# A change to a kernel

A Trainium2 kernel in raw Bass. Each change is traced through the code before it is run; then its result is given, and at the end why.

## The inputs

The reference program's inputs, by name, type and shape:

~~~text
x: float32 [8, 128, 64, 64]
L0_conv_w_theta: float32 [64, 128]
L0_conv_w_phi: float32 [64, 128]
L0_conv_w_g: float32 [64, 128]
L0_conv_w_last: float32 [128, 64]
L1_conv_conv_w: float32 [64, 128, 3, 3]
L1_conv_bn1_g: float32 [64]
L1_conv_bn1_b: float32 [64]
L1_conv_bn1_m: float32 [64]
L1_conv_bn1_v: float32 [64]
L1_conv_cg1_w: float32 [4, 64, 1, 1]
L1_conv_cg1_b: float32 [4]
L1_conv_cgbn_g: float32 [4]
L1_conv_cgbn_b: float32 [4]
L1_conv_cgbn_m: float32 [4]
L1_conv_cgbn_v: float32 [4]
L1_conv_cg2_w: float32 [64, 4, 1, 1]
L1_conv_cg2_b: float32 [64]
L1_conv_tau: float32 [8, 1, 1]
L2_conv_w: float32 [128, 128, 3, 3]
L2_conv_b_conv: float32 [128]
L2_conv_bias: float32 [128]
L2_conv_up_filter: float32 [12]
L2_conv_down_filter: float32 [12]
L3_conv_qkv_w: float32 [384, 128]
L3_conv_o1_w: float32 [128, 128]
L3_conv_o2_w: float32 [128, 128]
L3_conv_kln_w: float32 [8, 1, 16]
L3_conv_kln_b: float32 [8, 1, 16]
L3_conv_vln_w: float32 [8, 1, 16]
L3_conv_vln_b: float32 [8, 1, 16]
~~~

## The kernel

This version passes the check below. Parts that the changes do not touch are left out, as marked.

~~~python
import concourse.bass as bass
from concourse import mybir
from contextlib import ExitStack
import numpy as np
B, C, H, W = 8, 128, 64, 64
N = H * W
CB = 64
BW = 512
ROW_STEP = 28
LEAD = 6
PAD_STEPS = (5, 8, 11, 14, 17, 20, 25)
ZW = C + 2
NB = N // BW
MC = N // 128
Z_STEPS, SCALE_STEPS, BACK_STEP, ADD_STEP = (5, 9), (7, 11), 13, 15
NS, NPH, NPL = 3, 6, 4
DIRECT = (MC // 2 - 1, MC - 1)
ADDS = MC - 3
TAPS = 9
MID = 4
# ... lines 21 to 28 stand in the diff
HU = 2 * HC + 6
HK = HU // 2
NR = HU - 128
WR = (128 - 12) // 2 + 1
RC = 12
# ... lines 34 to 44 stand in the diff
TG = 7
NT, ND = -(-H // TG), -(-CR // TG)
GS = 13
SETUP = 12
# ... lines 49 to 54 stand in the diff
    return ap.unsqueeze(dim).broadcast_to(shape)
def build(nc, T, out):
    f32, f32r = mybir.dt.float32, mybir.dt.float32r
    ALU, ACT, AX = mybir.AluOpType, mybir.ActivationFunctionType, mybir.AxisListType
    ctx = ExitStack()
    with ctx:
# ... lines 61 to 66 left out
        X = sb("X", [C, N])
        Xi = X[:, :].rearrange("p (h w) -> p h w", h=H)
        ident = sb("ident", [128, 128])
# ... lines 70 to 72 left out
        w1s = sb("w1s", [C, TAPS, 2 * CB], f32r)
# ... lines 74 to 79 left out
        hdft, wdft, iwdft, ihdft = sb("hdft", [128, 2 * KH]), sb("wdft", [128, 128]), sb("iwdft", [128, 128]), sb("ihdft", [128, W])
# ... lines 81 to 83 left out
        b3, upm, dnm = sb("b3", [C, 3]), sb("upm", [HC, HU]), sb("dnm", [HK, 2, DW])
        upH, upL = sb("upH", [128, HU], f32r), sb("upL", [128, HU], f32r)
        upf = sb("upf", [C, 12])
        dnw = sb("dnw", [128, W])
        dnr = sb("dnr", [RC * NR, RC, W - WR])
        wkvc, wkm = sb("wkvc", [C, 2 * C]), sb("wkm", [C, 2 * HEADS])
# ... lines 90 to 95 left out
        def place(name, at, shape, dt=f32):
            size = -(-int(np.prod(shape[1:])) * 4 // 64) * 64
            assert at + size <= ARENA, name
            return nc.alloc_sbuf_tensor_at(name, shape, dt, offset=arena_at + at), at + size
        ThH, at = place("ThH", 0, [128, N], f32r)
        PhS, at = place("PhS", at, [128, N], f32r)
        ThL, at = place("ThL", at, [CB + 2, N], f32r)
        PhA, at = place("PhA", at, [CB + 2, N], f32r)
        gA, at = place("gA", at, [128, MC, 2 * CB + 1], f32r)
        PH, at = place("PH", at, [128, NPH, BW], f32r)
        PL, at = place("PL", at, [128, NPL, BW], f32r)
        sumA, at = place("sumA", at, [128, 2, BW])
        sumB, at = place("sumB", at, [128, BW])
        YH, at = place("YH", at, [128, BW])
        YL, at = place("YL", at, [128, BW])
        rec, at = place("rec", at, [128, 4])
        Zs, at = place("Zs", at, [128, 4, C])
        mx8, at = place("mx8", at, [128, 2, 4, NB])
        mxHL, at = place("mxHL", at, [128, 4, 2])
# ... lines 115 to 122 stand in the diff
        F1, at = place("F1", at, [128, CR, H])
        T1, at = place("T1", at, [128, KH, CR])
        FF, at = place("FF", at, [128, KH, CB])
        FFh, at = place("FFh", at, [128, 2, CB])
        SG, at = place("SG", at, [128, KH, CB])
        RG, at = place("RG", at, [128, KH * H])
# ... lines 129 to 134 stand in the diff
        XhL, at = place("XhL", at, [HC, HC, C], f32r)
        Xc, ax = place("Xc", at, [128, HC * HC])
        Z, at = place("Z", at, [HK, 2, W, C])
        XrH, ax = place("XrH", ax, [128, C, NR], f32r)
        XrL, ax = place("XrL", ax, [128, C, NR], f32r)
# ... lines 140 to 152 stand in the diff
        rs3, at = place("rs3", at, [128, 4, 32])
        uu, at = place("uu", pads_at, [128, 2, BW])
        tt, at = place("tt", at, [128, 2, BW])
        oo, at = place("oo", at, [128, 2, BW])
        w1, at = place("w1", 0, [C, TAPS, CB])
        w3, at = place("w3", at, [C, TAPS, C])
        wkv, at = place("wkv", at, [C, 2 * C])
        bank = [ctx.enter_context(nc.psum_tensor(f"bank{i}", [128, BW], f32)) for i in range(8)]
        psT = (bank[2], bank[3], bank[6], bank[7])
# ... lines 162 to 173 left out
        xr_padded, xg_padded = sem("xr_padded"), sem("xg_padded")
        mx_step, rec_ready, gh_done = sem("mx_step"), sem("rec_ready"), sem("gh_done")
        names = """setup zero1 p1H_done p1L_done c1_ready c1_moved c1_summed f_done tr_ready tr_act tr_dve
            gram_ready gram_step ffh_done ht_ready ht_act ht_dve wt_ready wt_act r_ready r_done sg_ready sg_done cg_used
            of_ready sq_done sqs_ready root_done xa_done il_ready il_act il_dve ik_ready abs_done xb_done
# ... lines 179 to 192 left out
        def plain(engine):
            engine.nop(nofuse=True)
# ... lines 195 to 200 left out
        def _(sp):
            for dst, name in weights:
                sp.dma_start(dst[tuple([slice(None)] * len(T[name].shape))], T[name]).then_inc(w_in, 16)
            for k in range(NB):
                sp.dma_start(X[:, k * BW:(k + 1) * BW], x_v[0, :, k * BW:(k + 1) * BW]).then_inc(x_in[k], 16)
            def finish(b, more):
                for k in range(NB):
# ... lines 208 to 210 left out
                    if more:
                        sp.wait_ge(t_done, b * NB + (k + 1) + START)
                        sp.dma_start(X[:, ck], x_v[b + 1, :, ck]).then_inc(x_in[k], 16)
# ... lines 214 to 236 left out
        def _(pe):
            def keep_warm(to, n):
                for _ in range(n):
                    pe.matmul(to[:, :], w3H[:, 0, :], w3H[:, 0:4, :], start=True, stop=True)
# ... lines 241 to 308 left out
            def one(b, j, par):
                g = b * NB + j
                for i in range(MC):
                    T = j * MC + i
# ... lines 313 to 327 left out
                    if not is_last(j):
                        to, s = ahead(T + LEAD)
# ... lines 330 to 340 left out
            def conv1(b):
                for r in range(NB):
# ... lines 343 to 353 left out
                    for t in range(TAPS):
                        ky, kx = divmod(t, 3)
# ... lines 356 to 360 left out
            def spectra(b):
# ... lines 362 to 401 left out
                for k in range(KH):
                    half = FFh[:, k // 32, :] if k % 32 == 0 else FF[:, k, :]
                    last = pe.matmul(bank[4][0:CB, 0:CB], FF[:, k, :], half, start=k == 0, stop=k == KH - 1)
                last.then_inc(gram_ready, 1)
            def channel_attention(b):
                pe.wait_ge(gram_step, b * GS + 13)
                for r in range(NB):
                    if r >= 2:
                        pe.wait_ge(sq_done, b * NB + (r - 1))
                    pe.matmul(bank[2 + r % 2][:, :], att[:, :], Fc[:, r * BW:(r + 1) * BW], start=True, stop=True).then_inc(of_ready, 1)
# ... lines 412 to 419 left out
            def gates(b):
                pe.wait_ge(cg_used, (b + 1) * 5)
                for q in range(16):
# ... lines 423 to 427 left out
                    if q == 6:
                        pe.wait_ge(gram_step, b * GS + 5)
                        plain(pe)
                        pe.matmul(bank[4][0:CB, CB:2 * CB], gram[:, :], dmat[:, :], start=True, stop=True).then_inc(gram_step, 1)
                    if q == 12:
                        pe.wait_ge(gram_step, b * GS + 11)
                        plain(pe)
                        pe.matmul(bank[4][0:CB, 2 * CB:3 * CB], aexp[:, :], ident[0:CB, 0:CB], start=True, stop=True).then_inc(gram_step, 1)
            def inverse(b):
                pe.wait_ge(il_act, (b + 1) * 8)
                pe.wait_ge(il_dve, (b + 1) * 8)
                for q in range(8):
                    if q >= 2:
                        pe.wait_ge(abs_done, b * 8 + (q - 1))
                    for s in range(8):
# ... lines 443 to 482 stand in the diff
                def down(g):
                    pe.wait_ge(ry_done, b * NRG + (g + 1))
                    if g >= 2:
# ... lines 486 to 502 stand in the diff
                    pe.wait_ge(s1_done, G - 1 + START)
                    for c in range(2):
                        ps = bank[s][0:HC, c * HU:(c + 1) * HU]
                        pe.matmul(ps, XgH[:, s, c, :], upH[:, :], start=True, stop=False)
                        pe.matmul(ps, XgH[:, s, c, :], upL[:, :], start=False, stop=False)
                        last = pe.matmul(ps, XgL[:, s, c, :], upH[:, :], start=False, stop=True)
                    last.then_inc(s1_ready, 1)
                def up_columns(G, s):
                    pe.wait_ge(s1_done, G + 1 + START)
                    pe.wait_ge(y_done, G - 1 + START)
                    ps = bank[2 + 2 * s][:, 0:2 * HU]
                    pe.matmul(ps, upH[:, 0:128], S1H[:, s, :], start=True, stop=False)
                    pe.matmul(ps, upH[:, 0:128], S1L[:, s, :], start=False, stop=False)
                    pe.matmul(ps, upL[:, 0:128], S1H[:, s, :], start=False, stop=True).then_inc(s2_ready, 1)
                def down_columns(G, s):
                    pe.wait_ge(y_done, G + 1 + START)
                    pe.wait_ge(z_done, G - 1 + START)
                    for c in range(2):
                        for h in range(2):
                            last = pe.matmul(bank[6 + s][0:HK, (c * 2 + h) * W:(c * 2 + h + 1) * W],
                                             Yt[:, s, c * HU + h * HK:c * HU + (h + 1) * HK], dnw[:, :], start=True, stop=True)
                    last.then_inc(s3_ready, 1)
                G0 = b * NGR
# ... lines 526 to 531 stand in the diff
                        up_rows(G + 2, s)
                        up_columns(G + 1, 1 - s)
                        down_columns(G, s)
                up_columns(G0 + (NGR - 1), 1)
                down_columns(G0 + (NGR - 2), 0)
                down_columns(G0 + (NGR - 1), 1)
            def down_rows(b, p):
                if p == 0:
                    keep_warm(bank[2], 4)
                    pe.wait_ge(z_done, (b + 1) * NGR + START)
                if p == 7:
                    pe.wait_ge(z_added, b + 1)
                if p >= 2:
                    pe.wait_ge((s4_act, s4_dve)[p % 2], b * 4 + p // 2)
# ... lines 546 to 561 stand in the diff
                    for s in range(2):
                        for h in range(2):
                            last = pe.matmul(bank[4 + h][0:CH + 1, 0:CH + 1], kvn[:, q % 2, 4 * s + 2 * h, :], kvn[:, q % 2, 4 * s + 2 * h + 1, :],
# ... lines 565 to 568 left out
                for q in range(NG3 + 3):
# ... lines 570 to 575 left out
                    if q >= NG3 - 1:
                        keep_warm(bank[1], 2)
                keep_warm(bank[2], 2)
# ... lines 579 to 582 left out
                keep_warm(bank[2], 2)
# ... lines 584 to 592 left out
                keep_warm(bank[2], 2)
                pe.wait_ge(mi_done, b + 1)
                pe.matmul(bank[0][:, C:2 * C], MI[:, :], o1t[:, :], start=True, stop=True).then_inc(gt_ready, 1)
            def mlp(b):
# ... lines 597 to 601 left out
                keep_warm(bank[2], 2)
                pe.wait_ge(gt_done, b + 1)
                for k in range(NB):
                    if k >= 2:
                        pe.wait_ge(u_done, b * NB + (k - 1))
                    pe.matmul(bank[k % 2][:, :], GTm[:, :], X[:, k * BW:(k + 1) * BW], start=True, stop=True).then_inc(u_ready, 1)
# ... lines 608 to 610 left out
            def layers(b):
                conv1(b)
                spectra(b)
                gates(b)
# ... lines 615 to 622 stand in the diff
            pe.wait_ge(w_in, 16 * len(weights))
            pe.wait_ge(consts, 1)
            pe.wait_ge(setup, SETUP)
            with pe.Fori(0, B) as b:
# ... lines 627 to 629 left out
                plain(pe)
                keep_warm(bank[0], 6)
# ... lines 632 to 641 left out
                keep_warm(psYL, 4)
# ... lines 643 to 645 left out
        def _(act):
            def prep(b):
                for k in range(NB):
                    ck = slice(k * BW, (k + 1) * BW)
                    act.wait_ge(th_ready, b * NB + (k + 1))
                    act.activation(ThH[:, ck], bank[k % 2][:, :], ACT.Copy).then_inc(thH_done, 1)
                    act.wait_ge(ph_ready, b * NB + (k + 1))
                    act.activation(PhS[:, ck], bank[(2, 5)[k % 2]][:, :], ACT.Copy).then_inc(phH_done, 1)
                    act.wait_ge(g_ready, b * NB + (k + 1))
                    act.activation(gA[:, 4 * k:4 * k + 4, 1:CB + 1], bank[6 + k % 2][:, 0:4 * CB].rearrange("p (s k) -> p s k", s=4), ACT.Copy).then_inc(gh_done, 1)
            def row(g, blk):
                act.wait_ge(row_ready, g + 1)
                act.activation(ThL[CB:CB + 2, blk], psZ[CB:CB + 2, :], ACT.Copy).then_inc(row_written, 1)
            def padded1(b, k):
                act.wait_ge(zero1, b + 1)
                act.wait_ge(x1_done, b * NB + (k + 1) + START)
                act.activation(PH1[:, DIL + 8 * k:DIL + 8 * k + 8, DIL:DIL + W], Xi[:, 8 * k:8 * k + 8, :], ACT.Copy).then_inc(p1H_done, 1)
            def save_high(g, j):
# ... lines 664 to 666 left out
                act.activation(YH[:, :], psYH[:, :], ACT.Copy).then_inc(yH_saved, 1)
            def one(b, j, par):
                g = b * NB + j
                for i in range(MC):
                    T = j * MC + i
# ... lines 672 to 682 left out
                    act.activation(PH[:, T % NPH, :], psS[T % NS][:, :], ACT.Copy).then_inc(ph_done, 1)
# ... lines 684 to 687 left out
            def layer1(b):
                def feature(r):
                    act.wait_ge(c1_summed, b * NB + (r + 1))
                    act.activation(Fc[0:CB, r * BW:(r + 1) * BW], c1s[:, r % 2, :], ACT.Gelu, bias=bn1b[:, :], scale=bn1s[:, :]).then_inc(f_done, 1)
                for r in range(NB):
                    act.wait_ge(c1_ready, b * NB + (r + 1))
                    act.activation(c1t[:, r % 2, :], bank[r % 2][CB:128, :], ACT.Copy).then_inc(c1_moved, 1)
# ... lines 695 to 700 left out
                for q in range(0, NT, 2):
                    h0, h1 = TG * q, min(TG * q + TG, H)
                    act.wait_ge(tr_ready, b * NT + (q + 1))
                    act.activation(F1[0:W, :, h0:h1], bank[2 + q % 2][0:W, 0:(h1 - h0) * CR].rearrange("p (h c) -> p c h", c=CR), ACT.Copy).then_inc(tr_act, 1)
# ... lines 705 to 710 left out
                for q in range(5):
                    k0, k1 = 8 * q, min(8 * q + 8, KH)
                    act.wait_ge(r_ready, b * 5 + (q + 1))
                    act.activation(RG[0:MID, k0 * H:k1 * H], bank[2 + q % 2][0:MID, 0:(k1 - k0) * H], ACT.Gelu, bias=cgb[:, :], scale=cgs[:, :]).then_inc(r_done, 1)
                for q in range(5):
                    k0, k1 = 8 * q, min(8 * q + 8, KH)
                    act.wait_ge(wt_ready, b * 5 + (q + 1))
                    act.activation(FF[:, k0:k1, :], bank[q % 2][:, 0:(k1 - k0) * CB].rearrange("p (k c) -> p k c", c=CB), ACT.Copy).then_inc(wt_act, 1)
# ... lines 719 to 724 left out
                for q in range(0, 16, 2):
# ... lines 726 to 729 left out
                    if q == 0:
                        act.wait_ge(gram_step, b * GS + 2)
                        act.activation(den[:, 0:1], gdiag[:, 0:1], ACT.Sqrt, scale=2.0, bias=eps6[0:CB, :]).then_inc(gram_step, 1)
                    if q == 8:
                        act.wait_ge(gram_step, b * GS + 8)
                        act.activation(aexp[:, :], alog[:, :], ACT.Exp, bias=amax[:, 0:1], accum_out=asum[:, 0:1]).then_inc(gram_step, 1)
# ... lines 736 to 748 left out
                def padded2(q):
                    act.wait_ge(xb_done, b * 8 + (q + 1))
                    act.activation(PH2[:, 2 + 8 * q:10 + 8 * q, 2:2 + W], Xi[:, 8 * q:8 * q + 8, :], ACT.Copy).then_inc(p2H_done, 1)
                act.wait_ge(zero2, b + 1)
                act.wait_ge(xa_done, (b + 1) * 8)
                for q in range(8):
                    act.wait_ge(ik_ready, b * 8 + (q + 1))
                    if q >= 2:
                        act.wait_ge(xb_done, b * 8 + (q - 1))
                    act.activation(absv[CB:128, q % 2, :], bank[2 + q % 2][CB:128, :], ACT.Abs).then_inc(abs_done, 1)
                    if q >= 1:
# ... lines 760 to 779 stand in the diff
                def relus(G, s):
                    act.wait_ge(s2_ready, G + 1)
                    act.wait_ge(y_done, G - 1 + START)
                    act.activation(Rl[:, s, :], bank[2 + 2 * s][:, 0:2 * HU], ACT.Relu, scale=0.8 * GAIN).then_inc(relu_done, 1)
# ... lines 784 to 794 left out
            def layer3(b):
                def deviations(q):
                    act.wait_ge(ss_done, b * NG3 + (q + 1))
# ... lines 798 to 805 stand in the diff
                        resampled(q // 2 + 2)
                    act.wait_ge(tok_ready, b * NG3 + (q + 1))
                    if q >= 2:
                        act.wait_ge(ss_done, b * NG3 + (q - 1))
                    act.activation(sq3[:, q % 2, :], psT[q % 4][:, :], ACT.Square).then_inc(sq3_done, 1)
# ... lines 811 to 827 left out
            act.activation(bn1s[:, :], bn[:, 3:4], ACT.Sqrt, bias=eps5[0:CB, :]).then_inc(setup, 1)
            act.activation(cgs[:, :], cgp[:, 4:5], ACT.Sqrt, bias=eps5[0:MID, :]).then_inc(setup, 1)
# ... lines 830 to 838 left out
        def _(v):
            def prep(b):
                for k in range(NB):
# ... lines 842 to 846 left out
                    v.tensor_tensor(ThL[0:CB, ck], bank[k % 2][0:CB, :], ThH[0:CB, ck].bitcast(f32), ALU.subtract).then_inc(thL_done, 1)
# ... lines 848 to 851 left out
                    v.tensor_tensor(PhS[CB:128, ck], bank[(2, 5)[k % 2]][CB:128, :], PhS[CB:128, ck].bitcast(f32), ALU.subtract).then_inc(phL_done, 1)
                    v.wait_ge(gh_done, b * NB + (k + 1))
                    v.tensor_tensor(gA[:, 4 * k:4 * k + 4, CB + 1:2 * CB + 1], bank[6 + k % 2][:, 0:4 * CB].rearrange("p (s k) -> p s k", s=4),
                                    gA[:, 4 * k:4 * k + 4, 1:CB + 1].bitcast(f32), ALU.subtract).then_inc(g_done, 1)
                for s in range(MC - 4, MC):
                    maximum(b, 0, s)
            def maximum(b, j, s):
                k, t = divmod(s, 4)
                v.wait_ge(a_ready, b * (2 * NB * MC) + (2 * (j * MC + s + 1) + START))
                v.reduce_max(mx8[:, j % 2, t, k:k + 1], psA[s % 2][:, :], AX.X).then_inc(a_used, 1)
            def maxima(b, j):
                v.wait_ge(a_used, b * (NB * MC) + (j + 1) * MC)
                v.reduce_max(psZ[:, 0:4], mx8[:, j % 2, :, :], AX.X)
                v.reduce_max(mxHL[:, :, 0].bitcast(f32r), mx8[:, j % 2, :, :], AX.X).then_inc(mx_step, 1)
                v.wait_ge(mx_step, b * NB + (j + 1))
                v.tensor_tensor(mxHL[:, :, 1], psZ[:, 0:4], mxHL[:, :, 0], ALU.subtract).then_inc(mx_ready, 1)
            def padded1(b, k):
                v.wait_ge(p1H_done, b * NB + (k + 1))
                r = slice(DIL + 8 * k, DIL + 8 * k + 8)
                v.tensor_tensor(PL1[:, r, DIL:DIL + W], Xi[:, 8 * k:8 * k + 8, :], PH1[:, r, DIL:DIL + W].bitcast(f32), ALU.subtract).then_inc(p1L_done, 1)
            def scaled(b, j, half):
                v.wait_ge(z_ready, b * (2 * NB) + (2 * j + half + 1))
# ... lines 874 to 877 left out
            def add(b, j):
# ... lines 879 to 883 left out
            def one(b, j, par):
                for i in range(MC):
                    T = j * MC + i
# ... lines 887 to 892 left out
                    to, s = ahead(T + LEAD - 1)
# ... lines 894 to 905 left out
            def layer1(b):
# ... lines 907 to 918 left out
                for q in range(1, NT, 2):
                    h0, h1 = TG * q, min(TG * q + TG, H)
                    v.wait_ge(tr_ready, b * NT + (q + 1))
                    v.tensor_copy(F1[0:W, :, h0:h1], bank[2 + q % 2][0:W, 0:(h1 - h0) * CR].rearrange("p (h c) -> p c h", c=CR)).then_inc(tr_dve, 1)
# ... lines 923 to 930 left out
                for q in range(5):
                    k0, k1 = 8 * q, min(8 * q + 8, KH)
                    v.wait_ge(sg_done, b * 5 + (q + 1))
                    v.tensor_tensor(GT[:, k0:k1, :], FF[:, k0:k1, :], SG[:, k0:k1, :], ALU.mult).then_inc(cg_used, 1)
# ... lines 935 to 950 left out
                v.tensor_scalar(rden[:, 1:2], rden[:, 0:1], tauc[:, 0:1], 2.0, ALU.mult, ALU.mult).then_inc(gram_step, 1)
# ... lines 952 to 954 left out
                v.scalar_tensor_tensor(out=alog[:, :], in0=bank[4][0:CB, CB:2 * CB], scalar=rden[:, 1:2], in1=headneg[:, :], op0=ALU.mult, op1=ALU.add).then_inc(gram_step, 1)
                v.wait_ge(gram_step, b * GS + 7)
                v.tensor_reduce(amax[:, 0:1], alog[:, :], AX.X, ALU.max, negate=True).then_inc(gram_step, 1)
# ... lines 958 to 961 left out
                v.tensor_scalar(aexp[:, :], aexp[:, :], asum[:, 1:2], None, ALU.mult).then_inc(gram_step, 1)
# ... lines 963 to 967 left out
                for r in range(NB):
                    v.wait_ge(root_done, b * NB + (r + 1))
                    ck = slice(r * BW, (r + 1) * BW)
                    v.tensor_tensor(X[0:CB, ck], X[0:CB, ck], rtv[:, r % 2, :], ALU.add).then_inc(xa_done, 1)
                def padded2(q):
                    v.wait_ge(p2H_done, b * 8 + (q + 1))
                    r = slice(2 + 8 * q, 10 + 8 * q)
                    v.tensor_tensor(PL2[:, r, 2:2 + W], Xi[:, 8 * q:8 * q + 8, :], PH2[:, r, 2:2 + W].bitcast(f32), ALU.subtract).then_inc(p2L_done, 1)
                for q in range(8):
                    v.wait_ge(abs_done, b * 8 + (q + 1))
                    xs = X[CB:128, q * BW:(q + 1) * BW]
                    v.tensor_tensor(xs, xs, absv[CB:128, q % 2, :], ALU.add).then_inc(xb_done, 1)
                    if q >= 1:
# ... lines 981 to 1022 stand in the diff
                    v.scalar_tensor_tensor(out=Yt[:, s, :], in0=bank[2 + 2 * s][:, 0:2 * HU], scalar=0.2 * GAIN, in1=Rl[:, s, :],
                                           op0=ALU.mult, op1=ALU.add).then_inc(y_done, 1)
                def keep(G, s, c):
                    v.wait_ge(s3_ready, G + 1 + START)
                    v.tensor_copy(Z[:, :, :, c], bank[6 + s][0:HK, 0:4 * W].rearrange("p (c q w) -> p q w c", c=2, q=2)).then_inc(z_done, 1)
                def rest(G, s):
                    v.wait_ge(s1h_done, G + 1)
                    v.tensor_tensor(S1L[0:HC, s, :], bank[s][0:HC, 0:2 * HU], S1H[0:HC, s, :].bitcast(f32), ALU.subtract).then_inc(s1_done, 1)
# ... lines 1031 to 1042 left out
                keep(G0 + (NGR - 2), 0, slice(C - 4, C - 2))
                keep(G0 + (NGR - 1), 1, slice(C - 2, C))
                v.wait_ge(z_done, (b + 1) * NGR + START)
                v.tensor_tensor(Z[:, :, WR:W, :], Z[:, :, WR:W, :], Zr[:, :, :, :], ALU.add).then_inc(z_added, 1)
# ... lines 1047 to 1054 stand in the diff
                        resampled((q - 2) // 2 + 3)
                    if q < NG3:
                        v.wait_ge(sq3_done, b * NG3 + (q + 1))
                        v.reduce_sum(ss3[:, q % 4, :], sq3[:, q % 2, :].rearrange("p (g d) -> p g d", d=HD), AX.X).then_inc(ss_done, 1)
# ... lines 1059 to 1061 left out
                    if q >= 2:
# ... lines 1063 to 1066 left out
                        v.tensor_tensor(kvn[:, p % 2, :, 0:CH].rearrange("p a (g d) -> p a g d", d=HD),
                                        psT[p % 4][:, :].rearrange("p (a g d) -> p a g d", g=HG, d=HD),
                                        rep(rs3[:, p % 4, :].rearrange("p (a g) -> p a g", g=HG), 3, HD), ALU.mult).then_inc(kvn_done, 1)
# ... lines 1070 to 1082 left out
                v.tensor_tensor(MI[:, :], bank[0][:, 0:C], ident[:, :], ALU.add).then_inc(mi_done, 1)
                v.wait_ge(gt_ready, b + 1)
                v.tensor_copy(GTm[:, :], bank[0][:, C:2 * C]).then_inc(gt_done, 1)
                for k in range(NB):
                    v.wait_ge(o2_ready, b * NB + (k + 1))
                    v.wait_ge(o_done, b * NB + max(k - 1, 0) + START)
                    v.tensor_tensor(tt[:, k % 2, :], bank[6 + k % 2][:, :], X[:, k * BW:(k + 1) * BW], ALU.add).then_inc(t_done, 1)
# ... lines 1090 to 1098 left out
            v.tensor_tensor(rden[0:MID, 0:1], cgp[:, 0:1], cgp[:, 3:4], ALU.subtract).then_inc(setup, 1)
            v.wait_ge(setup, 6)
            v.tensor_tensor(amax[:, 0:1], bn[:, 2:3], bn1s[:, :], ALU.mult)
            v.tensor_tensor(amax[0:MID, 1:2], rden[0:MID, 0:1], cgs[:, :], ALU.mult).then_inc(setup, 1)
# ... lines 1103 to 1111 left out
            v.tensor_copy(upH[0:HC, :], upm[:, :]).then_inc(ups, 1)
# ... lines 1113 to 1121 left out
            v.reduce_sum(wkm[:, :], wkv[:, :].rearrange("p (g d) -> p g d", d=HD), AX.X).then_inc(setup, 1)
# ... lines 1123 to 1139 left out
        def _(pool):
# ... lines 1141 to 1148 left out
            def sums(b, j, par):
                g = b * NB + j
                for i in range(2, MC):
                    if i in DIRECT:
                        continue
                    T = j * MC + i
                    to = sumB[:, :] if i % 2 else sumA[:, par, :]
                    of = PH[:, (T - 2) % NPH, :].bitcast(f32) if i < 4 else to
# ... lines 1157 to 1164 left out
                    pool.tensor_tensor(to, of, PH[:, T % NPH, :].bitcast(f32), ALU.add).then_inc(sum_step, 1)
                pool.wait_ge(sum_step, g * ADDS + (ADDS - 1))
                plain(pool)
                pool.tensor_tensor(sumA[:, par, :], sumA[:, par, :], sumB[:, :], ALU.add).then_inc(sum_step, 1)
            with pool.Fori(0, B) as b:
# ... lines 1170 to 1175 left out
                for k in range(NB):
# ... lines 1177 to 1180 left out
                    if k == 3:
                        for q in range(2):
                            pool.wait_ge(out_sem[q], b * (NB // 2) * 16 + START)
                        plain(pool)
# ... lines 1185 to 1189 left out
                plain(pool)
                pool.memset(Fc[CB:128, :], 0.0)
                pool.memset(F1[H:128, :, :], 0.0)
# ... lines 1193 to 1195 left out
                plain(pool)
# ... lines 1197 to 1199 left out
                plain(pool)
# ... lines 1201 to 1203 left out
                plain(pool)
                zeros((PH2, PL2), 2, zero2)
                pool.wait_ge(xb_done, (b + 1) * 8)
# ... lines 1207 to 1214 stand in the diff
                pool.wait_ge(xg_padded, b + 1)
                pool.wait_ge(xt_dve, (b + 1) * XT)
                plain(pool)
                with pool.Fori(0, NGR // 2) as j:
                    for s in range(2):
                        pool.wait_ge(s1_ready, b * NGR + j * 2 + (s - 1) + START)
                        plain(pool)
                        pool.tensor_copy(XgH[0:HC, s, :, :], XhH[:, :, bass.ds((j * 2 + s) * 2, 2)].rearrange("p w c -> p c w")).then_inc(xg_done, 1)
                        pool.tensor_copy(XgL[0:HC, s, :, :], XhL[:, :, bass.ds((j * 2 + s) * 2, 2)].rearrange("p w c -> p c w")).then_inc(xg_done, 1)
def host(inp):
# ... lines 1225 to 1236 left out
    z["ident"] = np.eye(128, dtype=np.float32)
    g = lambda n: np.asarray(inp[n])
    z["w1"] = g("L1_conv_conv_w").reshape(CB, C, TAPS).transpose(1, 2, 0)
# ... lines 1240 to 1261 left out
    up = np.zeros((HC, HU), np.float32)
# ... lines 1263 to 1283 left out
    for name, part in (("lnk", "k"), ("lnv", "v")):
        w, bias = [g(f"L3_conv_{part}ln_{n}").reshape(2, CH) for n in "wb"]
# ... lines 1286 to 1288 left out
def kernel(**inputs):
# ... lines 1290 to 1294 left out
    T = {k: nc.dram_tensor(k, v.shape, _mybir.dt.float32, kind="ExternalInput").ap() for k, v in arrays.items()}
# ... lines 1296 to 1299 left out
~~~

## The check

Each version is built for the chip and then run in the instruction-level simulator with its race detector on. The run must end, and the outputs must be finite and agree with the reference within bounds. A version can fail by a data race, a semaphore race, a deadlock, NaN or inf, wrong values, a read of memory that it has not written, or a refusal by the build. The simulator fills memory that was never written with NaN and refuses most reads of bytes that still belong to an earlier tile. The race detector takes semaphore waits and drains, with what follows from them, as order. Queue order serves between TensorE's matmuls and transposes, except in the row-tile case below; on another engine it does not order a compute instruction's write after an earlier compute instruction's read, whatever the distance. It also counts as data races, when nothing orders them, two engines on one PSUM bank and 32-partition quadrant, reads included; two matmuls from different row tiles of one tiling mode into one bank and quadrant; and two Pool instructions in which different Q7 cores both read or both write the same 16 partitions, the cores being counted from each operand's start partition. A wait on an engine's compute instruction covers its earlier compute instructions. Most reads of SBUF or PSUM bytes last written under another tensor's name are refused, padding included.

## Change 1, to the kernel above

~~~diff
--- before.py
+++ after.py
@@ -21,8 +21,7 @@
 CR = CB + MID
 KH = W // 2 + 1
 DIL = 3
-XT = 20
-FIR = 36
+FIR = 12
 HP1 = H + 2 * DIL
 HP2 = H + 4
 HC = H + 2
@@ -34,11 +33,15 @@
 NRG = -(-C // RC)
 CROWS = 6
 NR2 = HC // CROWS
+CONV_ORDER = [0, 1, NR2 - 1, *range(2, NR2 - 1)]
+TG3 = CROWS // 2
+FIR_AT, XR_AT, PAST_AT = 3, 4, 5
+XR = 3
+XT = 2 * NR2 + XR
 HEADS, HD = 8, 16
 EPS_BN = 1e-5
 GAIN = float(np.sqrt(2.0))
 NG3 = N // 256
-ORDER = [0, 4, 1, 5, 2, 6, 3, 7]
 CH, HG = C // 2, 4
 DW = 2 * H
 NGR = C // 2
@@ -49,6 +52,13 @@
 START = 4
 def chans(g):
     return min(RC, C - RC * g)
+def turned(e, half):
+    return 2 * e + half + (XR if e >= XR_AT else 0)
+def conv_rows(e, half):
+    return CROWS * CONV_ORDER[e] + TG3 * half
+def past_round(e, third):
+    g = 3 * (e - PAST_AT) + third
+    return g if 0 <= g < NRG + 2 else None
 def rep(ap, dim, n):
     shape = list(ap.unsqueeze(dim).shape)
     shape[dim] = n
@@ -115,8 +125,6 @@
         pads_at = at
         PH1, at = place("PH1", pads_at, [128, HP1, HP1], f32r)
         PL1, _ = place("PL1", at, [128, HP1, HP1], f32r)
-        PH2, at = place("PH2", pads_at, [128, HP2, HP2], f32r)
-        PL2, _ = place("PL2", at, [128, HP2, HP2], f32r)
         c1t, at = place("c1t", 0, [CB, 2, BW])
         c1s, at = place("c1s", at, [CB, 2, BW])
         Fc, at = place("Fc", at, [128, N])
@@ -129,6 +137,8 @@
         GT, at = place("GT", at, [128, KH, CB])
         U, at = place("U", at, [128, H, CB])
         absv, at = place("absv", at, [128, 2, BW])
+        PH2, at = place("PH2", at, [128, HP2, HP2], f32r)
+        PL2, small_at = place("PL2", at, [128, HP2, HP2], f32r)
         sqv, at = place("sqv", 0, [128, 2, BW])
         rtv, at = place("rtv", at, [CB, 2, BW])
         XhH, at = place("XhH", 0, [HC, HC, C], f32r)
@@ -140,13 +150,13 @@
         Xcr, ax = place("Xcr", ax, [C, HC, NR // 2, 2])
         RlR, ax = place("RlR", ax, [RC * NR, 2, HU])
         YtR, ax = place("YtR", ax, [RC * NR, 2, HU])
+        Zr, at = place("Zr", small_at, [HK, 2, W - WR, C])
         XgH, at = place("XgH", at, [128, 2, 2, HC], f32r)
         XgL, at = place("XgL", at, [128, 2, 2, HC], f32r)
         S1H, at = place("S1H", at, [128, 2, 2 * HU], f32r)
         S1L, at = place("S1L", at, [128, 2, 2 * HU], f32r)
         Rl, at = place("Rl", at, [128, 2, 2 * HU])
         Yt, at = place("Yt", at, [128, 2, 2 * HU])
-        Zr, at = place("Zr", at, [HK, 2, W - WR, C])
         sq3, at = place("sq3", 0, [128, 2, BW])
         ss3, at = place("ss3", at, [128, 4, 32])
         sd3, at = place("sd3", at, [128, 4, 32])
@@ -443,40 +453,56 @@
                         last = pe.matmul(bank[2 + q % 2][CB:128, s * W:(s + 1) * W], U[:, 8 * q + s, :], ihdft[:, :], start=True, stop=True)
                     last.then_inc(ik_ready, 1)
             def conv2(b):
-                for r in range(NR2):
+                for e, r in enumerate(CONV_ORDER):
                     pe.wait_ge(p2H_done, b * NB + min((CROWS * r + CROWS - 1) // 8 + 1, NB))
                     pe.wait_ge(p2L_done, b * NB + min((CROWS * r + CROWS - 1) // 8 + 1, NB))
-                    if r >= 2:
-                        pe.wait_ge(c2_done, b * NR2 + (r - 1))
+                    if e >= 2:
+                        pe.wait_ge(c2_done, b * NR2 + (e - 1))
                     n = 0
                     for t in range(TAPS):
                         ky, kx = divmod(t, 3)
                         for wt, part in ((w3H, PH2), (w3H, PL2), (w3L, PH2)):
-                            last = pe.matmul(bank[r % 2][:, 0:CROWS * HC], wt[:, t, :], part[:, CROWS * r + ky:CROWS * r + ky + CROWS, kx:kx + HC],
+                            last = pe.matmul(bank[e % 2][:, 0:CROWS * HC], wt[:, t, :], part[:, CROWS * r + ky:CROWS * r + ky + CROWS, kx:kx + HC],
                                              start=n == 0, stop=n == 3 * TAPS - 1)
                             n += 1
-                    last.then_inc(c2_ready, 1)
-            def rows_first(b):
-                pe.wait_ge(c2_done, (b + 1) * NR2)
-                for q in range(17):
-                    if q >= 4:
-                        pe.wait_ge(xt_dve, b * XT + (q - 3))
-                    for s in range(min(4, HC - 4 * q)):
-                        last = pe.transpose(bank[2 + q % 4][0:HC, s * C:(s + 1) * C], Xc[:, 4 * q + s::HC], ident[:, :])
+                        if t == TAPS - 1:
+                            last.then_inc(c2_ready, 1)
+                            if e == XR_AT:
+                                turn_last(b)
+                        if t % 3 == 2:
+                            if e >= 1 and t < TAPS - 1:
+                                turn(b, e - 1, t // 3)
+                            past(b, past_round(e, t // 3))
+                turn(b, NR2 - 1, 0)
+                turn(b, NR2 - 1, 1)
+                keep_warm(bank[0], 6)
+            def turn(b, e, half):
+                q = turned(e, half)
+                pe.wait_ge(c2_done, b * NR2 + (e + 1))
+                if q >= 4:
+                    pe.wait_ge(xt_dve, b * XT + (q - 3))
+                for s in range(TG3):
+                    row = conv_rows(e, half) + s
+                    last = pe.transpose(bank[2 + q % 4][0:HC, s * C:(s + 1) * C], Xc[:, row * HC:(row + 1) * HC], ident[:, :])
+                last.then_inc(xt_ready, 1)
+            def turn_last(b):
+                rows_ = Xcr[:, :, :, :].rearrange("p w m k -> p (w m k)")
+                pe.wait_ge(fir_step, (b + 1) * FIR)
+                for k in range(XR):
+                    q = 2 * XR_AT + k
+                    pe.wait_ge(xt_dve, b * XT + (q - 3))
+                    for s in range(min(4, NR - 4 * k)):
+                        last = pe.transpose(bank[2 + q % 4][0:HC, s * C:(s + 1) * C], rows_[:, 4 * k + s::NR], ident[:, :])
                     last.then_inc(xt_ready, 1)
-                columns_ = Xcr[:, :, :, :].rearrange("p h m k -> p (h m k)")
-                pe.wait_ge(fir_step, (b + 1) * FIR)
-                for q in range(17, XT):
-                    pe.wait_ge(xt_dve, b * XT + (q - 3))
-                    for s in range(min(4, NR - 4 * (q - 17))):
-                        last = pe.transpose(bank[2 + q % 4][0:HC, s * C:(s + 1) * C], columns_[:, 4 * (q - 17) + s::NR], ident[:, :])
-                    last.then_inc(xt_ready, 1)
-            def past(b):
-                def up(g):
+            def past(b, g):
+                def up():
+                    if g == 0:
+                        pe.wait_ge(xt_dve, b * XT + (2 * XR_AT + XR))
+                        pe.wait_ge(abs_done, (b + 1) * 8)
                     if g >= 2:
                         pe.wait_ge(ry_done, b * NRG + (g - 1))
                     of = slice(g * RC * NR, (g * RC + chans(g)) * NR)
-                    ps = bank[g % 2][0:chans(g) * NR, 0:HU]
+                    ps = bank[6][0:chans(g) * NR, g % 2 * 256:g % 2 * 256 + HU]
                     pe.matmul(ps, xrH[:, of], upH[:, :], start=True, stop=False)
                     pe.matmul(ps, xrH[:, of], upL[:, :], start=False, stop=False)
                     pe.matmul(ps, xrL[:, of], upH[:, :], start=False, stop=True).then_inc(r1_ready, 1)
@@ -486,17 +512,14 @@
                         pe.wait_ge(zr_done, b * NRG + (g - 1))
                     n, k = chans(g) * (W - WR), chans(g) * NR
                     for h in range(2):
-                        last = pe.matmul(bank[6 + g % 2][0:HK, h * n:(h + 1) * n], YtR[0:k, g % 2, h * HK:(h + 1) * HK], dnr[0:k, 0:chans(g), :], start=True, stop=True)
+                        last = pe.matmul(bank[7][0:HK, g % 2 * 256 + h * n:g % 2 * 256 + (h + 1) * n], YtR[0:k, g % 2, h * HK:(h + 1) * HK], dnr[0:k, 0:chans(g), :], start=True, stop=True)
                     last.then_inc(r3_ready, 1)
                 xrH, xrL = [t[:, :, :].rearrange("p c k -> p (c k)") for t in (XrH, XrL)]
-                pe.wait_ge(xt_dve, (b + 1) * XT)
-                for g in range(NRG + 2):
+                if g is not None:
                     if g < NRG:
-                        up(g)
+                        up()
                     if g >= 2:
                         down(g - 2)
-                keep_warm(bank[2], 4)
-                pe.wait_ge(zr_done, (b + 1) * NRG)
             def resample(b):
                 def up_rows(G, s):
                     pe.wait_ge(xg_done, 2 * (G + 1))
@@ -526,6 +549,7 @@
                 up_rows(G0, 0)
                 up_rows(G0 + 1, 1)
                 up_columns(G0, 0)
+                pe.wait_ge(zr_done, (b + 1) * NRG)
                 with pe.Fori(0, NGR // 2 - 1) as j:
                     for s in range(2):
                         G = b * NGR + j * 2 + s
@@ -546,16 +570,15 @@
                 for s in range(8):
                     for h in range(2):
                         n = min(DW, BW - s * H)
-                        last = pe.matmul(bank[p % 2][:, s * H:s * H + n], Z[:, h, 8 * ORDER[p] + s, :], dnm[:, h, 0:n], start=h == 0, stop=h == 1)
+                        last = pe.matmul(bank[p % 2][:, s * H:s * H + n], Z[:, h, 8 * p + s, :], dnm[:, h, 0:n], start=h == 0, stop=h == 1)
                 last.then_inc(s4_ready, 1)
             def keys_values(b):
                 def tokens(q):
-                    pe.wait_ge(s4_act, b * 4 + (q // 4 + 1))
-                    pe.wait_ge(s4_dve, b * 4 + (q // 4 + 1))
+                    pe.wait_ge((s4_act, s4_dve)[q // 2 % 2], b * 4 + (q // 4 + 1))
                     if q >= 4:
                         pe.wait_ge(kvn_done, b * NG3 + (q - 3))
                     for s in range(2):
-                        last = pe.matmul(psT[q % 4][:, s * 2 * C:(s + 1) * 2 * C], X[:, 2 * q + s::W // 2], wkvc[:, :], start=True, stop=True)
+                        last = pe.matmul(psT[q % 4][:, s * 2 * C:(s + 1) * 2 * C], X[:, 256 * q + 128 * s:256 * q + 128 * (s + 1)], wkvc[:, :], start=True, stop=True)
                     last.then_inc(tok_ready, 1)
                 def product(q):
                     pe.wait_ge(kvn_done, b * NG3 + (q + 1))
@@ -615,8 +638,6 @@
                 channel_attention(b)
                 inverse(b)
                 conv2(b)
-                rows_first(b)
-                past(b)
                 resample(b)
                 keys_values(b)
                 mlp(b)
@@ -760,20 +781,35 @@
                         padded2(q - 1)
                 padded2(7)
             def layer2(b):
-                for r in range(NR2):
-                    act.wait_ge(c2_ready, b * NR2 + (r + 1))
-                    act.activation(Xc[:, r * CROWS * HC:(r + 1) * CROWS * HC], bank[r % 2][:, 0:CROWS * HC], ACT.Identity, bias=b3[:, 2:3]).then_inc(c2_done, 1)
-                act.wait_ge(xr_padded, b + 1)
-                for q in range(XT):
-                    n = min(4, HC - 4 * q) if q < 17 else min(4, NR - 4 * (q - 17))
-                    to = XhH[:, 4 * q:4 * q + n, :] if q < 17 else XrH[0:HC, :, 4 * (q - 17):4 * (q - 17) + n].rearrange("p c k -> p k c")
+                def turn(e, half):
+                    q, r = turned(e, half), conv_rows(e, half)
                     act.wait_ge(xt_ready, b * XT + (q + 1))
-                    act.activation(to, bank[2 + q % 4][0:HC, 0:n * C].rearrange("p (w c) -> p w c", w=n), ACT.Copy).then_inc(xt_act, 1)
-                for g in range(NRG):
-                    act.wait_ge(r1_ready, b * NRG + (g + 1))
-                    if g >= 2:
-                        act.wait_ge(ry_done, b * NRG + (g - 1))
-                    act.activation(RlR[0:chans(g) * NR, g % 2, :], bank[g % 2][0:chans(g) * NR, 0:HU], ACT.Relu, scale=0.8 * GAIN).then_inc(rr_done, 1)
+                    act.activation(XhH[:, r:r + TG3, :], bank[2 + q % 4][0:HC, 0:TG3 * C].rearrange("p (w c) -> p w c", w=TG3), ACT.Copy).then_inc(xt_act, 1)
+                def turn_last():
+                    act.wait_ge(xr_padded, b + 1)
+                    for k in range(XR):
+                        q, n = 2 * XR_AT + k, min(4, NR - 4 * k)
+                        act.wait_ge(xt_ready, b * XT + (q + 1))
+                        act.activation(XrH[0:HC, :, 4 * k:4 * k + n].rearrange("p c k -> p k c"), bank[2 + q % 4][0:HC, 0:n * C].rearrange("p (w c) -> p w c", w=n), ACT.Copy).then_inc(xt_act, 1)
+                def past(g):
+                    if g is not None and g < NRG:
+                        k = chans(g) * NR
+                        act.wait_ge(r1_ready, b * NRG + (g + 1))
+                        if g >= 2:
+                            act.wait_ge(ry_done, b * NRG + (g - 1))
+                        act.activation(RlR[0:k, g % 2, :], bank[6][0:k, g % 2 * 256:g % 2 * 256 + HU], ACT.Relu, scale=0.8 * GAIN).then_inc(rr_done, 1)
+                for e, r in enumerate(CONV_ORDER):
+                    for third in range(3):
+                        if third == 2:
+                            act.wait_ge(c2_ready, b * NR2 + (e + 1))
+                            act.activation(Xc[:, r * CROWS * HC:(r + 1) * CROWS * HC], bank[e % 2][:, 0:CROWS * HC], ACT.Identity, bias=b3[:, 2:3]).then_inc(c2_done, 1)
+                            if e == XR_AT:
+                                turn_last()
+                        elif e >= 1:
+                            turn(e - 1, third)
+                        past(past_round(e, third))
+                turn(NR2 - 1, 0)
+                turn(NR2 - 1, 1)
                 def saved(G, s):
                     act.wait_ge(s1_ready, G + 1 + START)
                     act.activation(S1H[0:HC, s, :], bank[s][0:HC, 0:2 * HU], ACT.Copy).then_inc(s1h_done, 1)
@@ -798,8 +834,7 @@
                     act.activation(sd3[:, q % 4, :], ss3[:, q % 4, :], ACT.Sqrt, scale=1.0 / (HD - 1)).then_inc(sd_done, 1)
                 def resampled(p):
                     act.wait_ge(s4_ready, b * 8 + (p + 1))
-                    w = slice(8 * ORDER[p], 8 * ORDER[p] + 8)
-                    act.activation(Xi[:, :, w], bank[p % 2][:, :].rearrange("p (w h) -> p h w", w=8), ACT.Copy).then_inc(s4_act, 1)
+                    act.activation(X[:, p * BW:(p + 1) * BW], bank[p % 2][:, :], ACT.Copy).then_inc(s4_act, 1)
                 resampled(0)
                 for q in range(NG3):
                     if q % 4 == 0 and q // 2 + 2 < 8:
@@ -981,42 +1016,59 @@
                         padded2(q - 1)
                 padded2(7)
             def layer2(b):
-                image = Xc[:, :].rearrange("p (h w) -> p h w", h=HC)
-                for part, (block_, r0, r1) in enumerate(((6, 0, 36), (9, 36, 54), (NR2, 54, HC))):
-                    v.wait_ge(c2_done, b * NR2 + block_)
+                image = Xc[:, :].rearrange("p (h w) -> p w h", h=HC)
+                def last_rows():
+                    v.wait_ge(c2_done, b * NR2 + (CONV_ORDER.index(NR2 - 1) + 1))
                     n = 0
                     for d in range(4, -2, -1):
                         m = min(NR // 2, 2 + d)
                         for p in range(2):
-                            tap, to, of = upf[:, 2 * d + p + 2:2 * d + p + 3], Xcr[:, r0:r1, 0:m, p], image[:, r0:r1, 64 - d:64 - d + m]
+                            tap, to, of = upf[:, 2 * d + p + 2:2 * d + p + 3], Xcr[:, :, 0:m, p], image[:, :, 64 - d:64 - d + m]
                             if n >= 2:
-                                v.wait_ge(fir_step, b * FIR + (part * 12 + n - 1))
+                                v.wait_ge(fir_step, b * FIR + (n - 1))
                                 v.scalar_tensor_tensor(out=to, in0=of, scalar=tap, in1=to, op0=ALU.mult, op1=ALU.add).then_inc(fir_step, 1)
                             else:
                                 v.tensor_scalar(to, of, tap, None, ALU.mult).then_inc(fir_step, 1)
                             n += 1
-                v.wait_ge(xr_padded, b + 1)
-                for q in range(XT):
-                    n = min(4, HC - 4 * q) if q < 17 else min(4, NR - 4 * (q - 17))
-                    to, of = [t[0][:, 4 * q:4 * q + n, :] if q < 17 else t[1][0:HC, :, 4 * (q - 17):4 * (q - 17) + n].rearrange("p c k -> p k c")
-                              for t in ((XhL, XrL), (XhH, XrH))]
+                def turn(e, half):
+                    q, r = turned(e, half), conv_rows(e, half)
                     v.wait_ge(xt_act, b * XT + (q + 1))
-                    v.tensor_tensor(to, bank[2 + q % 4][0:HC, 0:n * C].rearrange("p (w c) -> p w c", w=n), of.bitcast(f32), ALU.subtract).then_inc(xt_dve, 1)
+                    v.tensor_tensor(XhL[:, r:r + TG3, :], bank[2 + q % 4][0:HC, 0:TG3 * C].rearrange("p (w c) -> p w c", w=TG3), XhH[:, r:r + TG3, :].bitcast(f32), ALU.subtract).then_inc(xt_dve, 1)
+                def turn_last():
+                    v.wait_ge(xr_padded, b + 1)
+                    for k in range(XR):
+                        q, n = 2 * XR_AT + k, min(4, NR - 4 * k)
+                        to, of = [t[0:HC, :, 4 * k:4 * k + n].rearrange("p c k -> p k c") for t in (XrL, XrH)]
+                        v.wait_ge(xt_act, b * XT + (q + 1))
+                        v.tensor_tensor(to, bank[2 + q % 4][0:HC, 0:n * C].rearrange("p (w c) -> p w c", w=n), of.bitcast(f32), ALU.subtract).then_inc(xt_dve, 1)
                 def kept(g):
+                    n = 2 * chans(g) * (W - WR)
                     v.wait_ge(r3_ready, b * NRG + (g + 1))
                     v.tensor_copy(Zr[:, :, :, g * RC:g * RC + chans(g)],
-                                  bank[6 + g % 2][0:HK, 0:2 * chans(g) * (W - WR)].rearrange("p (h c w) -> p h w c", h=2, c=chans(g))).then_inc(zr_done, 1)
-                for g in range(NRG):
-                    v.wait_ge(rr_done, b * NRG + (g + 1))
-                    if g >= 2:
-                        v.wait_ge(r3_ready, b * NRG + (g - 1))
-                    k = chans(g) * NR
-                    v.scalar_tensor_tensor(out=YtR[0:k, g % 2, :], in0=bank[g % 2][0:k, 0:HU], scalar=0.2 * GAIN, in1=RlR[0:k, g % 2, :],
-                                           op0=ALU.mult, op1=ALU.add).then_inc(ry_done, 1)
+                                  bank[7][0:HK, g % 2 * 256:g % 2 * 256 + n].rearrange("p (h c w) -> p h w c", h=2, c=chans(g))).then_inc(zr_done, 1)
+                def past(g):
+                    if g is None:
+                        return
+                    if g < NRG:
+                        k = chans(g) * NR
+                        v.wait_ge(rr_done, b * NRG + (g + 1))
+                        if g >= 2:
+                            v.wait_ge(r3_ready, b * NRG + (g - 1))
+                        v.scalar_tensor_tensor(out=YtR[0:k, g % 2, :], in0=bank[6][0:k, g % 2 * 256:g % 2 * 256 + HU], scalar=0.2 * GAIN, in1=RlR[0:k, g % 2, :],
+                                               op0=ALU.mult, op1=ALU.add).then_inc(ry_done, 1)
                     if g >= 2:
                         kept(g - 2)
-                kept(NRG - 2)
-                kept(NRG - 1)
+                for e in range(NR2):
+                    for third in range(3):
+                        if e == XR_AT and third == 2:
+                            turn_last()
+                        if e >= 1 and third < 2:
+                            turn(e - 1, third)
+                        past(past_round(e, third))
+                    if e == FIR_AT:
+                        last_rows()
+                turn(NR2 - 1, 0)
+                turn(NR2 - 1, 1)
                 def leaky(G, s):
                     v.wait_ge(relu_done, G + 1)
                     v.wait_ge(s3_ready, G - 1 + START)
@@ -1047,8 +1099,7 @@
             def layer3(b):
                 def resampled(p):
                     v.wait_ge(s4_ready, b * 8 + (p + 1))
-                    w = slice(8 * ORDER[p], 8 * ORDER[p] + 8)
-                    v.tensor_copy(Xi[:, :, w], bank[p % 2][:, :].rearrange("p (w h) -> p h w", w=8)).then_inc(s4_dve, 1)
+                    v.tensor_copy(X[:, p * BW:(p + 1) * BW], bank[p % 2][:, :]).then_inc(s4_dve, 1)
                 resampled(1)
                 for q in range(NG3 + 2):
                     if q % 4 == 2 and (q - 2) // 2 + 3 < 8:
@@ -1207,8 +1258,6 @@
                 plain(pool)
                 pool.memset(XrH[CB:128, :, :].bitcast(f32), 0.0)
                 pool.memset(XrL[CB:128, :, :].bitcast(f32), 0.0).then_inc(xr_padded, 1)
-                pool.wait_ge(c2_ready, (b + 1) * NR2)
-                plain(pool)
                 for part in (XgH, XgL, S1H, S1L):
                     last = pool.memset(part[CB:128].bitcast(f32), 0.0)
                 last.then_inc(xg_padded, 1)
~~~

### Trace

1. Diff inventory.
 - Constants: FIR 36→12; XT is now 2*11+3=25; CONV_ORDER, `turned`, `conv_rows` and `past_round` are new; ORDER goes.
 - Arena: PH2/PL2 move to after absv, Zr moves to `small_at`, and Xg/S1/Rl/Yt follow it.
 - PE: conv2 (banks 0/1) now interleaves `turn` (banks 2–5) and `past` (banks 6 and 7, each cut into two 256-column halves). `rows_first` goes. The zr_done wait moves into `resample`. `down_rows` and `tokens` change order and waits.
 - ACT and DVE: layer2 is interleaved to match, the FIR runs over rows, and `resampled` writes contiguous X.
 - Pool: the c2_ready wait before the Xg/S1 memsets goes.

2. Counts. HC=66, NR2=11, HU=138, HK=69, NR=10, W-WR=5, NRG=11. `turned` gives q=0..7 for e=0..3. `turn_last` uses 2*XR_AT+k = 8, 9, 10. e=4 gives 11, 12 and e=10 gives 23, 24. That makes 25, equal to XT. `past_round` gives g=0..2 at e=5, 9..11 at e=8 and 12 at e=9 third 0, then None. All 13 rounds appear once, and PE, ACT and DVE take q and g in the same order.

3. FIR. Does `last_rows` read unwritten Xc? For d=4 the rows are 60..64, for d=3 they are 61..65, and for d=-1 only 65. All lie in conv block 10, which is at index 2 of CONV_ORDER. The wait is c2_done ≥ 11b+3, which covers it. Taps n=0,1 write all five m for both phases, and n≥2 waits fir_step ≥ n-1, covering tap n-2 of the same phase. Twelve increments match FIR.

4. Orientation. `Xc[:, row*HC:(row+1)*HC]` transposed gives [w, c], so XhH holds [w, h, c]. Xcr is [C, w, m, k], and `rows_[:, 4k+s::NR]` is one row across w, so the Xr path agrees. `down_rows` then yields (h, w) in order, and contiguous `X[:, p*BW:...]` is right. Z rows 59..63 belong only to p=7, which still waits z_added.

5. Tokens. q reads X columns 256q..256q+255, so block p=q//2. The wait picks s4_act for even p and s4_dve for odd p at count q//4+1: q=0 needs act 1, q=7 (p=3) needs dve 2, q=15 (p=7) needs dve 4. The right writer is covered each time.

6. Arena. c1t through absv end at 105792 (GT to 85312, U to 101696). PH2 is 105792–124288 and PL2 ends at 142784. XhH/XhL are 0–67584, Xc ends at 85056, XrH/XrL at 95296, Xcr at 97984 and YtR at 100288. Nothing written during conv2 overlaps PH2/PL2. Zr is 142784–147904, Xg and S1 end at 154560 and Yt at 159040. The former top was PL1 at 154496. ARENA's value is left out, so the `place` assertion cannot be decided here.

7. Pool's dropped wait. The Xg/S1 memsets now hit 147904–154560, beyond PL2, so conv2's reads no longer matter. The bytes last belonged to PL1. PH2 itself used to sit over PL1, so the earlier ordering that `zeros((PH2, PL2), ...)` needed after conv1 was required there; those wait lines are omitted.

8. Z over PH2/Xc/RlR. `keep` writes Z only after s3_ready, which PE raises after its conv2 reads and after `down` waited ry_done. DVE's own RlR reads are therefore ordered by that chain. Zr reaches the final add through PE's moved `zr_done` wait and DVE's z_done wait.

9. Deadlock? At e=4 PE raises c2_ready, then runs `turn_last`, which needs fir_step 12(b+1). DVE runs `last_rows` after e=3, needing only c2_done 3. ACT evacuates e=4 and then takes q=8..10; DVE follows. PE's up(0) at e=5 needs xt_dve 11, met by q=10. No cycle shows.

10. Turn banks. q and q-4 share a bank, and PE waits xt_dve ≥ q-3, so DVE has finished q-4, which itself followed ACT. Banks 2–5 are held whole by one q, so this closes.

11. Bank 6. Does the half-bank scheme separate the engines? PE writes `bank[6][0:chans(g) * NR, g % 2 * 256:...]`, ACT reads the same bank for Relu, and DVE reads it in the scalar_tensor_tensor. At e=5, t=2, PE runs up(0) on partitions 0..119, columns 0..137, and raises r1_ready to 11b+1. ACT then reads that. At t=5 PE runs turn(4,1), q=12, waiting c2_done ≥ 11b+5 and xt_dve ≥ 25b+9; both were already implied, since up(0) waited xt_dve 25b+11. Then up(1) runs: `if g >= 2` is false, so there is no ry_done wait. PE writes columns 256..393 of bank 6 with nothing ordering it after ACT's Relu of g=0 or DVE's read of g=0. The intervening nine matmuls are only time.

12. Do disjoint columns excuse that? The Trainium skill's PSUM page says a collision goes by bank and 32-partition quadrant, with disjoint columns of the bank still colliding. Partitions 0..119 touch all four quadrants for PE, ACT and DVE alike.

13. Is it only the first trip? For g=4, up(4) waits ry_done ≥ 11b+3, covering g=2, while ACT and DVE may still be reading g=3 in the other half. Also ACT's Relu for g=1 waits only r1_ready 11b+2, so it is unordered against DVE's read of g=0. The fault recurs every round.

14. Bank 7. down(g) waits zr_done ≥ g-1, covering kept(g-2), while kept(g-1) may still read the other half: down(1) has no zr_done wait and meets kept(0). This is the same conflict between PE and DVE. The replaced code used `bank[g % 2]` and `bank[6 + g % 2]`, a whole bank per parity, which those same waits fitted.

15. Weighing. Counts, layout overlaps, orientation and token waits close. The unseen ARENA limit is the only other doubt. The halved banks 6 and 7 keep waits sized for two separate banks, so up(1) against the Relu of g=0 is unordered in the first batch whatever the timing. The forecast is a PSUM bank conflict reported as a data race.

Verdict before the run: it fails with a data race (chance of passing: 5 in 100).

### Result

The version failed with a data race.

~~~text
PsumBankConflict: PSUM bank conflict (core 0): Activation READ(bank6) and the earlier PE WRITE(bank6) both use PSUM bank 6, partitions 0-31, and nothing orders them: the earlier instruction is PE instruction #2239 and engine Activation is only synchronized with PE instructions through #2224.
Prior Instruction I-4299 :  PE Matmult out=[dt.float32@bank6_set+256:[[512, 120], [1, 138]]] in=[dt.float32r@upH_sb_set:[[138, 128], [1, 138]], dt.float32r@XrL_87_set+120:[[1280, 128], [1, 120]]] start_tensor_calc=False stop_tensor_calc=True tile_size=(128, 128) tile_position=(0, 0)  update:S[r1_ready]++1
Current Instruction I-7745 : ACT Activation wait:S[r1_ready]>=R[Activation_tmp_7673] out=[dt.float32@RlR_89_set:[[276, 120], [1, 138]]] in=[dt.float32@bank6_set:[[512, 120], [1, 138]], 0, 1.1313708498984762, 0] func=ActivationFunctionType.Relu  update:S[rr_done]++1
~~~

## Trying a fix

Step 11 found it: PE #2239, up(1)'s last matmul at `bank6_set+256`, meets the Relu of g=0, I-7745, with Activation synchronized only through #2224; step 14 gives the bank 7 twin. Both `up` and `down` must wait for the preceding round's DVE reader.

~~~diff
--- before.py
+++ after.py
@@ -500,6 +500,6 @@
                         pe.wait_ge(xt_dve, b * XT + (2 * XR_AT + XR))
                         pe.wait_ge(abs_done, (b + 1) * 8)
-                    if g >= 2:
-                        pe.wait_ge(ry_done, b * NRG + (g - 1))
+                    if g >= 1:
+                        pe.wait_ge(ry_done, b * NRG + g)
                     of = slice(g * RC * NR, (g * RC + chans(g)) * NR)
                     ps = bank[6][0:chans(g) * NR, g % 2 * 256:g % 2 * 256 + HU]
@@ -509,6 +509,6 @@
                 def down(g):
                     pe.wait_ge(ry_done, b * NRG + (g + 1))
-                    if g >= 2:
-                        pe.wait_ge(zr_done, b * NRG + (g - 1))
+                    if g >= 1:
+                        pe.wait_ge(zr_done, b * NRG + g)
                     n, k = chans(g) * (W - WR), chans(g) * NR
                     for h in range(2):
~~~

`ry_done` at g covers DVE's read of round g-1, which followed its Relu through `rr_done`; the next Relu follows `r1_ready`, so all three engines alternate on bank 6. `zr_done` at g does the same for bank 7. Each awaited increment belongs to an earlier round in every engine's order, so no cycle appears. Counts and space stay. The remaining risk is a second fault hidden by this one, likely in omitted lines; passing is favoured. Chance of passing: 85 in 100.

The patched version passed the check.

The run confirms both waits together, not the bank 7 hunk alone; the patched version was not run on a chip. The patch cures the fault: each round's PE write now follows the preceding round's DVE read, and its Relu on bank 6. It keeps the interleaving and the halved banks, but gives up the overlap of `up` or `down` with the preceding round's reads, so the two halves no longer act as double buffers.

## Why change 1 failed

The deciding rule is the check's: two engines on one PSUM bank and quadrant need an order, whatever the columns. The Trainium skill's PSUM page agrees. Before the change `bank[g % 2]` and `bank[6 + g % 2]` kept neighbouring rounds apart. On a chip, accesses that overlap in time raise `PSUM_COLLISION` and mostly give colliding readers wrong data; whether they overlap here was not run.

The trace in hindsight. The forecast was right. Steps 11 and 12 decided it.

Step 7 is false in "PH2 itself used to sit over PL1". `pads_at` is 115200, so the old PH2 took 115200–133696, inside PH1 (to 134848). The old PL2, from 133696, reached PL1. Its "The bytes last belonged to PL1" misses 154496–154560, which lie past PL1's end. Step 7 also rests on the omitted lines before the printed `zeros` call.

Step 13's "recurs every round" is too wide: on bank 6, `up` of g=1 to 10 can meet the preceding round's readers, but rounds 11 and 12 have no `up`.

Step 6 left ARENA open; the build reached simulation, so the layout fitted. Step 14's bank 7 fault was not reported by the failing run; the patched version orders it as well.

To carry over. When two double-buffer slots are moved from two PSUM banks into two column ranges of one bank and use the same 32-partition quadrants, check that the waits order each engine's accesses to one slot against the other engines' accesses to the other slot, since waits sized for slot reuse leave neighbouring rounds unordered.
